# A change to a kernel

A Trainium2 kernel in Tile for eight cores. Each change is traced through the code before it is run; then its result is given, and at the end why.

## The inputs

From the reference program:

~~~python
kernel_name = 'mk_conv_preact_d2_conv_nchw256_c8e142'
~~~

The reference program's inputs, by name, type and shape, before any split over the cores:

~~~text
x: bfloat16 [8, 256, 96, 96]
L0_conv_w1: bfloat16 [256, 256]
L0_conv_b1: bfloat16 [256]
L0_conv_w2: bfloat16 [256, 256]
L0_conv_b2: bfloat16 [256]
L0_conv_w3: bfloat16 [256, 256]
L0_conv_b3: bfloat16 [256]
L0_conv_w_out: bfloat16 [256, 256]
L0_conv_temperature: bfloat16 [8, 1, 1]
L1_conv_Wq: bfloat16 [32, 256]
L1_conv_bq: bfloat16 [32]
L1_conv_Wk: bfloat16 [32, 256]
L1_conv_bk: bfloat16 [32]
L1_conv_Wv: bfloat16 [256, 256]
L1_conv_bv: bfloat16 [256]
~~~

## The kernel

This version passes the check below. Parts that the changes do not touch are left out, as marked.

~~~python
import math
import concourse.bass as bass
from concourse import mybir
from concourse.libnrt import PhysicalAddress, get_dma_mask_from_physical, logical_to_physical_core_id
from concourse.masks import make_block_diagonal, make_identity
AF = mybir.ActivationFunctionType
OP = mybir.AluOpType
AX = mybir.AxisListType
BF = mybir.dt.bfloat16
F32 = mybir.dt.float32
ET = mybir.EngineType
B, C, H, W = 8, 256, 96, 96
N = H * W
NC = 8
NS = N // NC
NT = NS // 128
NH = 3
TW = NS // NH
GN = 8 * N
RW = H // NC
BW = 1024 + 8
XW = 2 * RW * RW + 2 * RW
ZB = 2
LAND = 3
LAG = 7.0
QUEUE = 4
EARLY = 2
PI = math.pi
RANK = {"gath": -10000}
for kinds, rank in (
    ("hT hC hM hE hX xh", -160),
    ("c cT rs tb tab", 180),
    ("u s a", -70),
    ("z", -690),
    ("y x1", -550),
    ("ss sm sta", -160),
    ("xp xt", -45),
    ("gp var std nm Ws bp bqk kp h k", -380),
    ("kx kxm kxa", -430),
    ("kr kg ap at qn qp qT", 210),
    ("f o", -130),
    ("cred", -2000),
    ("done", 670),
):
    RANK.update((k, rank) for k in kinds.split())
GROUPS = [list(range(8))]
SYNC = mybir.DependencyInfo(mybir.DependencyClass.Sync, mybir.DependencyReason.DATA)
class Plan:
    def __init__(self, rings):
        self.size = dict(rings)
        self.ops = []
    def op(self, engine, us, fn, need=(), out=None, take=None, free=(), also=(), lag=0.2, table=None):
        takes = list(also) + ([(take, out)] if take else [])
        self.ops.append(dict(engine=engine, us=us, fn=fn, pri=100 * out[1] + RANK[out[0]], need=list(need), out=out, takes=takes, free=list(free), lag=lag, table=table))
    def emit(self):
        todo = sorted(range(len(self.ops)), key=lambda i: (self.ops[i]["pri"], i))
        at, idle, table, taken, gone = {}, {}, None, {r: [] for r in self.size}, {}
        now = 0.0
        def open_(ring, n):
            t, size = taken[ring], self.size[ring]
            return all(gone.get(t[j], 1e9) <= now for j in range(max(len(t) - size, 0), len(t) + n - size))
        while todo:
            picked = None
            for i in todo:
                o = self.ops[i]
                if idle.get(o["engine"], 0.0) > now or any(at.get(k, 1e9) > now for k in o["need"]):
                    continue
                rings = [r for r, _ in o["takes"]]
                if not all(open_(r, rings.count(r)) for r in set(rings)):
                    continue
                picked = i
                break
            if picked is None:
                now = min(t for t in (*idle.values(), *at.values(), *gone.values()) if t > now)
                continue
            o = self.ops[picked]
            todo.remove(picked)
            us = o["us"]
            if o["table"]:
                us += 1.28 if table != o["table"] else 0.0
                table = o["table"]
            for r, k in o["takes"]:
                taken[r].append(k)
            idle[o["engine"]] = now + us
            at[o["out"]] = now + us + o["lag"]
            for k in o["free"]:
                gone[k] = now + us + 0.1
            o["fn"]()
        self.length = now
def input_shard_spec():
    return {}
def kernel(tc, ins, outs):
# ... lines 93 to 95 left out
    PE, ACT, DVE, POOL, SP = nc.tensor, nc.scalar, nc.vector, nc.gpsimd, nc.sync
    pid_s = nc.sync.partition_id()
    pid_a = nc.scalar.partition_id()
    pid_v = nc.vector.partition_id()
    def bc(ap, shape):
        return ap.to_broadcast(shape)
    const = tc.sbuf_pool(name="const", bufs=1)
    with const as cp:
        bvr = cp.tile([1, 256], BF, name="bvr")
        xs = cp.tile([128, B, 2, NS], BF, name="xs")
        xh = cp.tile([128, B, 8, XW], BF, name="xh")
        gath = cp.tile([128, 8, BW], BF, name="gath")
        def rowsums(snd, f, ct, g):
            dst = snd[:, :, 288 + ct * RW + g:288 + ct * RW + g + 4]
            a, c = (bc(t.rearrange("p (u h) -> p u h", u=1), [128, 8, 4]) for t in (f[:, :, H], pre[:, g:g + 4]))
            DVE.tensor_tensor(dst, a, c, OP.mult)
        def shift(b, ps, cc, sem):
            def turn(g):
                p = ps([128, 4, 256], BF)
                for i in range(4):
                    for ct in range(2):
                        PE.transpose(p[:H, i, ct * 128:(ct + 1) * 128], in_=xs[:, b, ct, (g + i) * W:(g + i + 1) * W], identity=ident[:])
                xT = cp.tile([H, 4, 256], BF, name="xT", tag="xT", bufs=2)
                for i in (0, 2):
                    ACT.copy(xT[:, i:i + 2], p[:H, i:i + 2])
                return xT
            snd = cp.tile([128, 8, XW], BF, name="snd", tag="snd", bufs=2)
# ... lines 123 to 134 left out
            inc = cc.remote_dma_broadcast_einops(xh[:, b], snd[:], remote_sem=sem, rearrange="R p S f -> S p R f")
            cc.wait_inc(sem, inc, acquire=[xh[:, b]])
            yield
        psA = tc.psum_pool(name="psA", bufs=1)
        sbA = tc.sbuf_pool(name="sbA", bufs=1)
        pa = psA.__enter__()
        sa = sbA.__enter__()
        rows = sa.tile([1, 3 * 256 + 64 + 8], BF, name="rows")
        WO = sa.tile([128, 2, 256], BF, name="WO")
        WV = sa.tile([128, 2, 256], BF, name="WV")
        W1 = sa.tile([128, 2, 256], BF, name="W1")
        W2 = sa.tile([128, 2, 256], BF, name="W2")
        W3 = sa.tile([128, 2, 256], BF, name="W3")
        WQ = sa.tile([32, 256], BF, name="WQ")
        WK = sa.tile([32, 256], BF, name="WK")
        sbX = tc.sbuf_pool(name="sbX", bufs=1)
        sx_ = sbX.__enter__()
        X = sx_.tile([128, 2, H, W], BF, name="X")
# ... lines 153 to 156 left out
        def ld(r, eng):
            src = xb if eng is SP else xb2
            for j in range(2):
                eng.dma_start(out=X[:, j, r[0]:r[1], :], in_=src[:, j, r[0]:r[1], :])
        ld(lo[0], SP)
        ld(hi[0], ACT)
        for nm, t in (("L0_conv_w1", W1), ("L0_conv_w2", W2), ("L0_conv_w3", W3)):
# ... lines 164 to 166 left out
        for nm in ("L0_conv_b1", "L0_conv_b2", "L0_conv_b3", "L1_conv_bq", "L1_conv_bk"):
# ... lines 168 to 187 left out
        ident = cp.tile([128, 128], BF, name="ident")
        make_identity(nc, ident[:])
        nident = cp.tile([128, 128], BF, name="nident")
        DVE.tensor_scalar(nident[:], ident[:], -1.0, None, OP.mult)
        identf = sa.tile([128, 128], F32, name="identf")
        DVE.tensor_copy(identf[:], ident[:])
        ones = cp.tile([128, 128], BF, name="ones")
        DVE.memset(ones[:], 1.0)
        onesf = cp.tile([1, 1], F32, name="onesf")
        DVE.memset(onesf[:], 1.0)
        def tp(shape, dt=F32):
            return pa.tile(shape, dt, tag="tp", bufs=4, name="tp")
        W12T = sa.tile([128, 2, 512], BF, name="W12T")
        WOT = cp.tile([128, 2, 256], BF, name="WOT")
        WVT = cp.tile([128, 2, 256], BF, name="WVT")
        WQKT = cp.tile([128, 2, 64], BF, name="WQKT")
        def wtrans(src, dst, o0):
            p = tp([128, 2, 256], BF)
            for k in range(2):
                for m in range(2):
                    PE.transpose(p[:, k, m * 128:(m + 1) * 128], in_=src[:, m, k * 128:(k + 1) * 128], identity=ident[:])
            ACT.copy(dst[:, :, o0:o0 + 256], p[:])
        psG = tc.psum_pool(name="psG", bufs=1)
        pg = psG.__enter__()
        G = [pg.tile([128, 512], F32, name=f"G{i}", tag=f"G{i}") for i in range(4)]
        NEO = 4
        EOs = [sx_.tile([128, 2, 2, 258], BF, name=f"EO{i}") for i in range(NEO)]
        for t in EOs:
            POOL.memset(t[:, :, :, 256:258], 1.0)
        ez = sx_.tile([128, 2, 2, W], BF, name="ez")
        oz = sx_.tile([128, 2, 2, W], BF, name="oz")
        EH = sx_.tile([128, 2, 2, 258], BF, name="EH")
        chunks = [(i, min(i + 6, 48)) for i in range(1, 48, 6)]
        views = {}
        def evenodd(ck):
            if ck < len(chunks):
                h0, h1 = chunks[ck]
                nh = h1 - h0
                e = sx_.tile([128, 2, 6, W], BF, name="e", tag="e", bufs=2)
# ... lines 227 to 245 left out
        def turn2(i):
# ... lines 247 to 253 left out
            EO = EOs[i % NEO]
# ... lines 255 to 261 left out
        def gram(i):
            ck, two, _ = work[i]
            EO = lt = EOs[i % NEO]
# ... lines 265 to 267 left out
            for q, (_, n) in enumerate(two):
                st, last = i == 0 and q == 0, i + 1 == len(work) and q + 1 == len(two)
                l, r = lt[:, q], EO[:, q]
                PE.matmul(G[0][:, 0:257], lhsT=l[:n, 0, 0:128], rhs=r[:n, 0, 0:257], start=st, stop=last)
                PE.matmul(G[1][:, 0:129], lhsT=l[:n, 0, 128:256], rhs=r[:n, 0, 128:257], start=st, stop=last)
                PE.matmul(G[2][:, 0:256], lhsT=l[:n, 1, 0:128], rhs=r[:n, 1, 0:256], start=st, stop=last)
                PE.matmul(G[3][:, 0:128], lhsT=l[:n, 1, 128:256], rhs=r[:n, 1, 128:256], start=st, stop=last)
        with tc.manual_schedule(engines={ET.PE, ET.Activation, ET.DVE}):
            evenodd(0)
            evenodd(1)
            AHEAD = 2
# ... lines 279 to 281 left out
                    if work[i][2]:
                        evenodd(work[i][0] + 2)
                if i >= AHEAD:
                    gram(i - AHEAD)
        sbX.__exit__(None, None, None)
        wtrans(W1, W12T, 0)
        wtrans(W2, W12T, 256)
        g8 = cp.tile([128, 128], F32, name="g8")
        make_block_diagonal(nc, g8[:], 8)
        bd32 = cp.tile([128, 128], F32, name="bd32")
        make_block_diagonal(nc, bd32[:], 32)
        def itile(pool_, shape, name, pattern, base, mul, mask=None):
            ti = sa.tile(shape, mybir.dt.int32, name=name + "i")
            POOL.iota(ti[:], pattern=pattern, base=base, channel_multiplier=mul)
            if mask:
                DVE.tensor_scalar(ti[:], ti[:], mask, None, OP.bitwise_and)
            t = pool_.tile(shape, F32, name=name)
            DVE.tensor_copy(t[:], ti[:])
            return t
# ... lines 301 to 305 left out
        e0 = sa.tile([128, 128], F32, name="e0")
        DVE.tensor_scalar(e0[:], cyc[:], 0.0, 1.0 / 32, OP.is_equal, OP.mult)
        DVE.tensor_tensor(e0[:], e0[:], bd32[:], OP.mult)
        ang = sa.tile([128, 2, 128], F32, name="ang")
        pi_ = sa.tile([128, 128], mybir.dt.int32, name="pi_")
# ... lines 311 to 319 left out
        FC = sa.tile([128, 2, 128], BF, name="FC")
        DVE.scalar_tensor_tensor(FC[:], ang[:], 1.0 / 32, bc(bd32[:].rearrange("p (u d) -> p u d", u=1), [128, 2, 128]), OP.mult, OP.mult)
        sc_h = sa.tile([128, 2, H], F32, name="sc_h")
        scr = sa.tile([128, 2, H], F32, name="scr")
# ... lines 324 to 326 left out
        SEL = cp.tile([8, 4, 3, 8, 4], BF, name="SEL")
        sel = sa.tile([8, 4, H], BF, name="sel")
        r4i = sa.tile([8, 1], mybir.dt.int32, name="r4i")
        POOL.iota(r4i[:], pattern=[[1, 1]], base=0, channel_multiplier=1)
        DVE.tensor_scalar(r4i[:], r4i[:], 3, None, OP.bitwise_and)
        r4f = sa.tile([8, 5], F32, name="r4f")
# ... lines 333 to 335 left out
        selt = sa.tile([8, H], F32, name="selt")
# ... lines 337 to 340 left out
        hown = sa.tile([128, RW], F32, name="hown")
        DVE.tensor_copy(hown[:], hcol[:, bass.ds(pid_v * RW, RW)])
        DVE.tensor_scalar(hown[:], hown[:], 1e-3, None, OP.max)
        pre = cp.tile([128, RW], F32, name="pre")
        ACT.activation(pre[:], hown[:], AF.Sin, scale=PI / 96)
        DVE.tensor_scalar(pre[:], pre[:], 1.0 / 96, None, OP.mult)
        hp = sa.tile([RW, 1], F32, name="hp")
        DVE.tensor_copy(hp[:], hrow[:, bass.ds(pid_v * RW, 1)])
        DVE.tensor_scalar(hp[:], hp[:], 1e-3, None, OP.max)
        prp = sa.tile([RW, 1], F32, name="prp")
        ACT.activation(prp[:], hp[:], AF.Sin, scale=PI / 96)
        th = sa.tile([RW, 2, 2 * H - 1], F32, name="th")
# ... lines 353 to 358 left out
        tr = sa.tile([RW, 2 * H], BF, name="tr")
# ... lines 360 to 363 left out
        CT = cp.tile([H, RW, H + 1], BF, name="CT")
# ... lines 365 to 367 left out
        cols = cp.tile([128, 8], F32, name="cols")
        one1 = ones[0:1, 0:1]
        def col(dst, row_ap):
            PE.matmul(dst, lhsT=row_ap, rhs=one1, start=True, stop=True)
        rrow = sa.tile([1, 2, 4, 32], BF, name="rrow")
# ... lines 373 to 379 left out
        for i, nm in enumerate(("L1_conv_bq", "L1_conv_bk")):
            PE.matmul(cols_p[:, 320 + 32 * i:352 + 32 * i], lhsT=ones[0:1, :], rhs=rows[0:1, off[nm]:off[nm] + 32], start=True, stop=True)
        for ct in range(2):
# ... lines 383 to 386 left out
        b3c = sa.tile([128, 2], BF, name="b3c")
        DVE.tensor_copy(b3c[:], cols_p[:, 2:4])
        bqkb = cp.tile([128, 64], F32, name="bqkb")
        DVE.tensor_copy(bqkb[:], cols_p[:, 320:384])
        b2b = sa.tile([128, 64], F32, name="b2b")
        DVE.tensor_copy(b2b[:], cols_p[:, 64:128])
        st = sa.tile([128, 4], F32, name="st")
        junk = sa.tile([128, 128], F32, name="junk")
        dg = sa.tile([128, 4], F32, name="dg")
# ... lines 396 to 404 left out
        ur = sa.tile([1, 2, 256], F32, name="ur")
# ... lines 406 to 411 left out
        mom = sa.tile([128, 4], F32, name="mom")
        DVE.tensor_scalar(mom[:], gs[:, 0:4], 1.0 / GN, None, OP.mult)
        var = sa.tile([128, 2], F32, name="var")
# ... lines 415 to 418 left out
        s1 = sa.tile([128, 2], F32, name="s1")
        DVE.reciprocal(s1[:], var[:])
        dm = sa.tile([128, 2], F32, name="dm")
        DVE.scalar_tensor_tensor(dm[:], st[:, 0:2], 1.0 / N, mom[:, 0:2], OP.mult, OP.subtract)
        dmb = sa.tile([128, 2], BF, name="dmb")
        DVE.tensor_copy(dmb[:], dm[:])
        nm = sa.tile([128, 2, 2], BF, name="nm")
        DVE.tensor_scalar(nm[:, :, 0], mom[:, 0:2], -1.0, None, OP.mult)
        DVE.scalar_tensor_tensor(nm[:, :, 1], mom[:, 0:2], -1.0, nm[:, :, 0], OP.mult, OP.subtract)
        WsT = sa.tile([128, 2, 512], BF, name="WsT")
        for j in range(2):
            DVE.tensor_scalar(WsT[:, j], W12T[:, j], s1[:, j:j + 1], None, OP.mult)
        Qs = sa.tile([128, 384], F32, name="Qs")
        ACT.copy(Qs[:, 0:256], G[2][:, 0:256])
        ACT.copy(Qs[:, 256:384], G[3][:, 0:128])
        SR = sa.tile([128, 2, 2, 256], BF, name="SR")
# ... lines 435 to 444 left out
        prod = sa.tile([128, 2, 512], BF, name="prod")
# ... lines 446 to 454 left out
        T = sa.tile([128, 2, 256], BF, name="T")
        ACT.copy(T[:].rearrange("p a b -> p (a b)"), tp_[:])
        bp = tp([128, 512])
        for ct in range(2):
# ... lines 459 to 461 left out
        for ct, p0, cs, c0 in heads:
            for k in range(2):
                PE.matmul(bp[p0:p0 + 32, 256 + cs.start:256 + cs.stop], lhsT=bc(dmb[:, k:k + 1], [128, 32]), rhs=WsT[:, k, c0:c0 + 32], start=k == 0, stop=k == 1)
        be1 = sa.tile([128, 2], F32, name="be1")
        DVE.tensor_tensor(be1[:], bp[:, 0:2], cols[:, 0:2], OP.add)
        be2 = sa.tile([128, 64], F32, name="be2")
        DVE.tensor_tensor(be2[:], bp[:, 256:320], b2b[:], OP.add)
        nbe1 = sa.tile([128, 2], F32, name="nbe1")
        DVE.tensor_scalar(nbe1[:], be1[:], 2.0 * N, None, OP.mult)
        npp = tp([128, 512])
        for ct in range(2):
            for k in range(2):
                PE.matmul(npp[:, ct:ct + 1], lhsT=prod[:, k, ct * 128:(ct + 1) * 128], rhs=ones[:, 0:1], start=k == 0, stop=k == 1)
        for ct, p0, cs, c0 in heads:
            for k in range(2):
                PE.matmul(npp[p0:p0 + 32, 256 + cs.start:256 + cs.stop], lhsT=ones[:, 0:32], rhs=prod[:, k, c0:c0 + 32], start=k == 0, stop=k == 1)
        nq = sa.tile([128, 2], F32, name="nq")
# ... lines 479 to 481 left out
        nk = sa.tile([128, 64], F32, name="nk")
# ... lines 483 to 494 left out
        L = sa.tile([128, 2, 32], F32, name="L")
        mx = sa.tile([128, 2], F32, name="mx")
        sm = sa.tile([128, 2], F32, name="sm")
        A = sa.tile([128, 2, 128], BF, name="A")
        for ct, p0, cs, c0 in heads:
            for k in range(2):
                PE.matmul(qk[p0:p0 + 32, cs], lhsT=WsT[:, k, c0 - 256:c0 - 224], rhs=T[:, k, c0 - 256:c0 - 224], start=k == 0, stop=k == 1)
        for ct in range(2):
# ... lines 503 to 506 left out
        for ct in range(2):
# ... lines 508 to 510 left out
        for ct in range(2):
            DVE.scalar_tensor_tensor(A[:, ct].rearrange("p (u d) -> p u d", u=4), bc(L[:, ct:ct + 1], [128, 4, 32]), sm[:, ct:ct + 1], bd4, OP.mult, OP.mult)
        GT = sa.tile([128, 2, 2, 128], BF, name="GT")
        gp = tp([128, 2, 2, 128])
        for ct in range(2):
# ... lines 516 to 518 left out
        mine = sa.tile([128, BW], BF, name="mine")
        mineM = mine[:, 0:1024].rearrange("p (k m) -> p k m", k=2)
        cf = sa.tile([128, 4], F32, name="cf")
# ... lines 522 to 527 left out
        for q in range(4):
            sl = slice(q * 128, (q + 1) * 128)
            PE.matmul(c1p[:, q:q + 1], lhsT=GT[:, q // 2, q % 2], rhs=b3c[:, q // 2:q // 2 + 1], start=True, stop=False)
            for k in range(2):
                for z in range(2):
                    PE.matmul(c1p[:, q:q + 1], lhsT=mineM[:, k, sl], rhs=nm[:, k, z:z + 1], start=False, stop=k == 1 and z == 1)
        DVE.tensor_copy(cf[:], c1p[:, 0:4])
        DVE.tensor_copy(mine[:, 1024:1028], cf[:])
        DVE.tensor_tensor(mine[:, 1028:1032], cf[:], mine[:, 1024:1028], OP.subtract)
        with tc.collective(replica_groups=GROUPS, shared_outs=[gath[:]], sems=1) as cc:
            inc = cc.remote_dma_broadcast_einops(gath[:], mine[:], remote_sem=cc.sems[0], repeat="R p f -> S p R f")
            cc.wait_inc(cc.sems[0], inc, acquire=[gath[:]])
        wtrans(WO, WOT, 0)
        wtrans(WV, WVT, 0)
# ... lines 542 to 546 left out
        with tc.collective(replica_groups=GROUPS, shared_outs=[xh[:]], sems=EARLY, stream="x") as ccx:
            for b in range(EARLY):
                for _ in shift(b, lambda sh, dt: pS.tile(sh, dt, tag="sh", bufs=4, name="sh"), ccx, ccx.sems[b]):
                    pass
        psS.__exit__(None, None, None)
        psA.__exit__(None, None, None)
        sbA.__exit__(None, None, None)
        with tc.sbuf_pool(name="sbB", bufs=1) as sb, tc.psum_pool(name="psB", bufs=1) as pb:
            def sml(shape, dt=F32):
                return pb.tile(shape, dt, tag="ps", bufs=8, name="ps")
            def t_(name, shape, dt, bufs=2):
                return sb.tile(shape, dt, name=name, tag=name, bufs=bufs)
            stas = [sb.tile([128, 8, 4], F32, name=f"sta{i}") for i in range(4)]
            kxas = [sb.tile([128, 8, 128], BF, name=f"kxa{i}") for i in range(2)]
            lands = [sb.tile([128, 7, NS], BF, name=f"land{i}") for i in range(LAND)]
            shared = [t[:] for t in (*stas, *kxas, *lands, xh)]
            plan = Plan({"sml": 8, "t": 2, "z": ZB, "x1T": 2, "snd": 2, "xT": 2, "tab": 2, "rs": 2, "h": 1, "kxa": 2})
            op = plan.op
            op("NET", 6.0, lambda: None, out=("gath", 0))
            stores = []
            def store(dst, src):
                i = SP.dma_start(out=dst, in_=src, cond=(pid_s == 0)).ins
                if len(stores) >= QUEUE:
                    tc.add_manual_dep(i, stores[-QUEUE].name, SYNC, reason="short queue")
                stores.append(i)
            def shift_ops(b):
                d = {}
                def turn(g):
                    def pe():
                        d["p", g] = p = sml([128, 4, 256], BF)
                        d["xT", g] = cp.tile([H, 4, 256], BF, name="xT", tag="xT", bufs=2)
                        for i in range(4):
                            for ct in range(2):
                                PE.transpose(p[:H, i, ct * 128:(ct + 1) * 128], in_=xs[:, b, ct, (g + i) * W:(g + i + 1) * W], identity=ident[:])
                    def dve():
                        DVE.tensor_copy(d["xT", g][:], d["p", g][:H])
                    op("PE", 0.54, pe, out=("hT", b, g), take="sml", also=[("xT", ("hC", b, g))])
                    op("DVE", 0.6, dve, need=[("hT", b, g)], out=("hC", b, g), free=[("hT", b, g)])
                def mul(g, ct):
                    def pe():
                        if g == 0 and ct == 0:
                            d["snd"] = cp.tile([128, 8, XW], BF, name="snd", tag="snd", bufs=2)
                        d["f", g, ct] = f = sml([128, 4, 128])
                        for i in range(4):
                            PE.matmul(f[:, i, 0:H + 1], lhsT=d["xT", g][:, i, ct * 128:(ct + 1) * 128], rhs=CT[:, g + i], start=True, stop=True)
                    def act():
                        f = d["f", g, ct]
                        dst = d["snd"][:, :, ct * 144:(ct + 1) * 144].rearrange("p s (m h) -> p s m h", h=RW)[:, :, :, g:g + 4]
                        ACT.copy(dst.rearrange("p s m h -> p h s m"), f[:, :, H - 1::-1].rearrange("p h (s m) -> p h s m", s=8))
                    def dve():
                        rowsums(d["snd"], d["f", g, ct], ct, g)
                    op("PE", 0.21, pe, need=[("hC", b, g)], out=("hM", b, g, ct), take="sml", free=[("hC", b, g)] if ct else [],
                       also=[("snd", ("hS", b))] if g == 0 and ct == 0 else [])
                    op("ACT", 0.37, act, need=[("hM", b, g, ct)], out=("hE", b, g, ct))
                    op("DVE", 0.07, dve, need=[("hM", b, g, ct), ("hE", b, g, ct)], out=("hX", b, g, ct), free=[("hM", b, g, ct)])
                def send():
                    sem = cc.sems[4 * B + b]
                    inc = cc.remote_dma_broadcast_einops(xh[:, b], d["snd"][:], remote_sem=sem, rearrange="R p S f -> S p R f")
                    cc.wait_inc(sem, inc, acquire=[xh[:, b]])
                for g in range(0, RW, 4):
                    turn(g)
                for g in range(0, RW, 4):
                    for ct in range(2):
                        mul(g, ct)
                op("POOL", 0.5, send, need=[("hX", b, g, ct) for g in range(0, RW, 4) for ct in range(2)], out=("xh", b), lag=8.0, free=[("hS", b)])
            def sum_ops(b):
                d = {}
                gM = gath[:, b, 0:1024].rearrange("p (k m) -> p k m", k=2)
                x1 = xs[:, b]
                have = [("gath", 0)] + ([("xh", b)] if b >= EARLY else [])
                def c_pe():
                    d["cTp"] = sml([8, 128], BF)
                    PE.transpose(d["cTp"][:], in_=gath[:, b, 1024:1032], identity=ident[:])
                def c_dve():
                    d["cT"] = t_("cT", [8, 128], BF)
                    DVE.tensor_copy(d["cT"][:], d["cTp"][:])
                def sums_act():
                    d["rs"] = rs = t_("rs", [128, 2, 3, 8, 4], BF)
                    for k in range(2):
                        ACT.copy(rs[:, k], xh[:, b, :, 288 + RW * k:288 + RW * (k + 1)].rearrange("p r (j h) -> p j r h", j=3))
                def tab_pe():
                    d["tbp"] = tbp = sml([H, 4, 128])
                    for k in range(2):
                        PE.matmul(tbp[:].rearrange("p q c -> p (q c)"), lhsT=d["rs"][:, k].rearrange("p j r h -> p (j r h)"), rhs=gM[:, k], start=k == 0, stop=k == 1)
                    for q in range(4):
                        PE.matmul(tbp[:, q], lhsT=SEL[:, q].rearrange("p j r h -> p (j r h)"), rhs=d["cT"][:], start=False, stop=True, skip_group_check=True)
                def tab_dve():
                    d["tab"] = t_("tab", [H, 4, 128], BF)
                    DVE.tensor_copy(d["tab"][:], d["tbp"][:])
                op("PE", 0.1, c_pe, need=have, out=("c", b), take="sml", also=[("tab", ("tab", b))])
                op("DVE", 0.13, c_dve, need=[("c", b)], out=("cT", b), free=[("c", b)])
                op("ACT", 0.25, sums_act, need=have[1:], out=("rs", b), take="rs")
                op("PE", 0.8, tab_pe, need=[("cT", b), ("rs", b)], out=("tb", b), take="sml", free=[("rs", b)])
                op("DVE", 0.6, tab_dve, need=[("tb", b)], out=("tab", b), free=[("tb", b)])
                def unit(ct, ri):
                    q, m = 2 * ct + ri, 2 * ct + 1 - ri
                    def pe():
                        if q == 0:
                            d["z"] = t_("z", [128, 2, NS], BF, ZB)
                        if ri:
                            d["t", ct] = t_("t", [128, 1, NS], BF, 2)
                        for h in range(NH):
                            d["re", q, h] = re = sml([128, RW * 8, 4])
                            for k in range(2):
                                rhs = xh[:, b, :, k * 144:(k + 1) * 144].rearrange("p r (m h) -> p m r h", h=RW)[:, :, :, 4 * h:4 * h + 4]
                                PE.matmul(re[:].rearrange("p u h -> p (u h)"), lhsT=gM[:, k, m * 128:(m + 1) * 128], rhs=rhs, start=k == 0, stop=k == 1)
                        for h in range(NH):
                            g = slice(32 * h, 32 * h + 32)
                            one = (ident if ri else nident)[g, g].rearrange("p (o u) -> p o u", o=1)
                            PE.matmul(d["re", q, h][:].rearrange("p (m r) h -> p m (r h)", m=RW), lhsT=d["tab"][g, q], rhs=bc(one, [32, RW, 32]), start=False, stop=True, skip_group_check=True)
                    def evac(h):
                        def act():
                            dst = (d["t", ct][:, 0] if ri else d["z"][:, ct]).rearrange("p (u j h) -> p u j h", j=3, h=4)[:, :, h]
                            ACT.activation(dst, d["re", q, h][:], AF.Square)
                        op("ACT", 0.38, act, need=[("u", b, q)], out=("s", b, q, h), free=[("u", b, q, h)])
                    op("PE", 1.4, pe, need=[("tab", b)] + ([("u", b, q - 1)] if ri else []), out=("u", b, q), free=[("tab", b)] if q == 3 else [],
                       also=[("sml", ("u", b, q, h)) for h in range(NH)] + ([("t", ("t", b, ct))] if ri else []) + ([] if q else [("z", ("z", b))]))
                    for h in range(NH):
                        evac(h)
                def add(ct):
                    def pool():
                        z = d["z"][:, ct]
                        POOL.tensor_tensor(z, z, d["t", ct][:, 0], OP.add)
                    op("POOL", 1.3, pool, need=[("s", b, 2 * ct + r, h) for r in range(2) for h in range(NH)], out=("a", b, ct), free=[("t", b, ct)])
                def root():
                    ACT.activation(d["z"][:], d["z"][:], AF.Sqrt)
                for ct in range(2):
                    for ri in range(2):
                        unit(ct, ri)
                    add(ct)
                op("ACT", 2.1, root, need=[("a", b, 0), ("a", b, 1)], out=("z", b), table=3)
                def wout(ct, h):
                    cs = slice(h * TW, (h + 1) * TW)
                    def pe():
                        d["y", ct, h] = y = sml([128, TW])
                        for k in range(2):
                            PE.matmul(y[:], lhsT=WOT[:, k, ct * 128:(ct + 1) * 128], rhs=d["z"][:, k, cs], start=k == 0, stop=k == 1)
                    def dve():
                        if ct == 0 and h == 0:
                            d["stp"] = t_("stp", [128, 2, NH], F32)
                        x1h = x1[:, ct, cs]
                        DVE.scalar_tensor_tensor(x1h, d["y", ct, h][:], 1.0, x1h, OP.mult, OP.add, accum_out=d["stp"][:, ct, h:h + 1])
                    op("PE", 0.4, pe, need=[("z", b)], out=("y", b, ct, h), take="sml", free=[("z", b)] if ct and h == NH - 1 else [])
                    op("DVE", 0.47, dve, need=[("y", b, ct, h)] + ([("x1", b, 0, 0)] if ct or h else []), out=("x1", b, ct, h), free=[("y", b, ct, h)])
                def squares(ct):
                    def act():
                        if ct == 0:
                            d["stm"] = t_("stm", [128, 4], F32)
                        sq = t_("sq", [128, NS], BF, 1)
                        ACT.activation(sq[:], x1[:, ct], AF.Square, accum_out=d["stm"][:, 2 + ct:3 + ct])
                    op("ACT", 1.15, act, need=[("x1", b, ct, h) for h in range(NH)] + ([("ss", b, 0)] if ct else []), out=("ss", b, ct))
                def sums():
                    DVE.tensor_reduce(d["stm"][:, 0:2], d["stp"][:], AX.X, OP.add)
                for ct in range(2):
                    for h in range(NH):
                        wout(ct, h)
                    squares(ct)
                op("DVE", 0.07, sums, need=[("x1", b, c, h) for c in range(2) for h in range(NH)] + [("ss", b, 0)], out=("sm", b))
                def send():
                    sta = d["sta"] = stas[b % 4]
                    inc = cc.remote_dma_broadcast_einops(sta[:], d["stm"][:], remote_sem=cc.sems[b], repeat="R p f -> S p R f")
                    cc.wait_inc(cc.sems[b], inc, acquire=[sta[:]])
                op("POOL", 0.1, send, need=[("ss", b, 0), ("ss", b, 1), ("sm", b)], out=("sta", b), lag=LAG)
                def turn(g):
                    def pe():
                        d["xp", g] = p = sml([128, 3, 256], BF)
                        if g == 0:
                            d["x1T"] = t_("x1T", [128, NT, 256], BF, 2)
                        for q in range(3):
                            n0 = g * 384 + q * 128
                            for ct in range(2):
                                PE.transpose(p[:, q, ct * 128:(ct + 1) * 128], in_=x1[:, ct, n0:n0 + 128], identity=ident[:])
                    def dve():
                        DVE.tensor_copy(d["x1T"][:, g * 3:g * 3 + 3], d["xp", g][:])
                    op("PE", 0.4, pe, need=[("x1", b, c, g) for c in range(2)] + ([("xp", b, 0)] if g else []), out=("xp", b, g), take="sml",
                       also=[("x1T", ("x1T", b))] if g == 0 else [])
                    op("DVE", 0.47, dve, need=[("xp", b, g)] + ([("xt", b, g - 1)] if g else []), out=("xt", b, g), free=[("xp", b, g)])
                for g in range(3):
                    turn(g)
                def gp_pe():
                    d["gp"] = gp = sml([128, 32])
                    PE.matmul(gp[:], lhsT=g8[:], rhs=d["sta"][:].rearrange("p r f -> p (r f)"), start=True, stop=True)
                def gp_dve():
                    gp = d["gp"]
                    mom = t_("mom", [128, 4], F32)
                    DVE.tensor_reduce(mom[:], gp[:].rearrange("p (r f) -> p f r", f=4), AX.X, OP.add)
                    DVE.tensor_scalar(mom[:], mom[:], 1.0 / GN, None, OP.mult)
                    d["var"] = var = t_("var", [128, 2], F32)
                    DVE.tensor_tensor(var[:], mom[:, 0:2], mom[:, 0:2], OP.mult)
                    DVE.tensor_tensor(var[:], mom[:, 2:4], var[:], OP.subtract)
                    DVE.tensor_scalar(var[:], var[:], 0.0, 1e-5, OP.max, OP.add)
                    d["mom"] = mom
                def std_act():
                    d["std"] = t_("std", [128, 2], F32)
                    ACT.activation(d["std"][:], d["var"][:], AF.Sqrt)
                def nm_dve():
                    d["nmf"] = nmf = t_("nmf", [128, 2], F32)
                    DVE.tensor_scalar(nmf[:], d["mom"][:, 0:2], -1.0, None, OP.mult)
                    d["nm"] = nm = t_("nm", [128, 2, 2], BF)
                    DVE.tensor_copy(nm[:, :, 0], nmf[:])
                    DVE.tensor_tensor(nm[:, :, 1], nmf[:], nm[:, :, 0], OP.subtract)
                def ws_dve():
                    d["sc"] = t_("sc", [128, 2], F32, 3)
                    DVE.reciprocal(d["sc"][:], d["std"][:])
                    d["Ws"] = Ws = t_("Ws", [128, 2, 64], BF)
                    for k in range(2):
                        DVE.tensor_scalar(Ws[:, k], WQKT[:, k], d["sc"][:, k:k + 1], None, OP.mult)
# ... lines 754 to 758 left out
                def bp_pe():
                    d["bp"] = bp = sml([128, 64])
                    for k in range(2):
                        for z in range(2):
                            PE.matmul(bp[:], lhsT=bc(d["nm"][:, k, z:z + 1], [128, 128]), rhs=d["Ws"][:, k], start=k == 0 and z == 0, stop=k == 1 and z == 1)
                def bp_dve():
                    d["bqk"] = bqk = t_("bqk", [128, 1, 64], F32)
                    DVE.tensor_tensor(bqk[:, 0], d["bp"][:], bqkb[:], OP.add)
                op("PE", 0.15, bp_pe, need=[("Ws", b), ("nm", b)], out=("bp", b), take="sml")
                op("DVE", 0.1, bp_dve, need=[("bp", b)], out=("bqk", b), free=[("bp", b)])
                def qk(g, n0, n1):
                    def pe():
                        if g == 0:
                            d["h"] = t_("h", [128, NT, 64], F32, 1)
                        d["kp", g] = kp = sml([128, n1 - n0, 64])
                        for n in range(n0, n1):
                            for k in range(2):
                                PE.matmul(kp[:, n - n0], lhsT=x1[:, k, n * 128:(n + 1) * 128], rhs=d["Ws"][:, k], start=k == 0, stop=k == 1)
                    def dve():
                        DVE.tensor_tensor(d["h"][:, n0:n1], d["kp", g][:], bc(d["bqk"][:], [128, n1 - n0, 64]), OP.add)
                    op("PE", 0.034 * 2 * (n1 - n0), pe, need=[("Ws", b)] + ([("kp", b, 0)] if g else []), out=("kp", b, g), take="sml",
                       also=[] if g else [("h", ("h", b))])
                    op("DVE", 0.42 - 0.06 * g, dve, need=[("kp", b, g), ("bqk", b)] + ([("h", b, 0)] if g else []), out=("h", b, g), free=[("kp", b, g)])
                qk(0, 0, 5)
                qk(1, 5, 9)
                def soft():
                    d["qk"] = t_("qk", [128, NT, 64], BF, 3)
                    ACT.activation(d["qk"][:], d["h"][:], AF.Softplus)
                op("ACT", 0.65, soft, need=[("h", b, 0), ("h", b, 1)], out=("k", b), free=[("h", b)], table=24)
                def kx_pe():
                    d["kx"] = kx = sml([128, 3, 32])
                    for g in range(3):
                        for n in range(NT):
                            lt = ones[:] if g == 2 else d["x1T"][:, n, g * 128:(g + 1) * 128]
                            PE.matmul(kx[:, g], lhsT=lt, rhs=d["qk"][:, n, 32:64], start=n == 0, stop=n == NT - 1)
                def kx_dve():
                    kx = d["kx"]
                    ks = t_("ks", [128, 32], F32)
                    DVE.tensor_copy(ks[:], kx[:, 2])
                    d["kxm"] = kxm = t_("kxm", [128, 4, 32], BF)
                    for ct in range(2):
                        DVE.scalar_tensor_tensor(kxm[:, ct], ks[:], d["nmf"][:, ct:ct + 1], kx[:, ct], OP.mult, OP.add)
                    DVE.tensor_copy(kxm[:, 2], ks[:])
                    DVE.tensor_tensor(kxm[:, 3], ks[:], kxm[:, 2], OP.subtract)
                def kx_send():
                    d["kxa"] = kxa = kxas[b % 2]
                    inc = cc.remote_dma_broadcast_einops(kxa[:], d["kxm"][:].rearrange("p a b -> p (a b)"), remote_sem=cc.sems[B + b], repeat="R p f -> S p R f")
                    cc.wait_inc(cc.sems[B + b], inc, acquire=[kxa[:]])
                op("PE", 0.72, kx_pe, need=[("k", b)] + [("xt", b, g) for g in range(3)], out=("kx", b), take="sml", free=[("x1T", b)])
                op("DVE", 0.65, kx_dve, need=[("kx", b)], out=("kxm", b), free=[("kx", b)])
                op("POOL", 0.1, kx_send, need=[("kxm", b)], out=("kxa", b), lag=LAG, take="kxa")
                def kr_pe():
                    d["kr"] = kr = sml([128, 128])
                    for r in range(8):
                        PE.matmul(kr[:], lhsT=ident[:], rhs=d["kxa"][:, r], start=r == 0, stop=r == 7)
                def kr_dve():
                    kr = d["kr"]
                    d["kse"] = kse = t_("kse", [128, 1, 32], F32)
                    DVE.tensor_scalar(kse[:, 0], kr[:, 96:128], 1e-6, None, OP.add)
                    DVE.tensor_tensor(kse[:, 0], kse[:, 0], kr[:, 64:96], OP.add)
                    ksl = t_("ksl", [1, 1, 32], F32)
                    DVE.tensor_copy(ksl[:, 0], kr[0:1, 96:128])
                    d["ksb"] = ksb = t_("ksb", [1, 3, 32], BF)
                    DVE.tensor_tensor(ksb[:], bc(ksl[:], [1, 3, 32]), bc(kr[0:1, 64:96].rearrange("p (u d) -> p u d", u=1), [1, 3, 32]), OP.add)
                    d["kg"] = kg = t_("kg", [128, 2, 3, 32], BF)
                    for ct in range(2):
                        src = kr[:, ct * 32:(ct + 1) * 32].rearrange("p (u d) -> p u d", u=1)
                        DVE.tensor_scalar(kg[:, ct], bc(src, [128, 3, 32]), d["sc"][:, ct:ct + 1], None, OP.mult)
                op("PE", 0.53, kr_pe, need=[("kxa", b)], out=("kr", b), take="sml", free=[("kxa", b)])
                op("DVE", 1.05, kr_dve, need=[("kr", b)], out=("kg", b), free=[("kr", b)])
                def at_pe():
                    d["ap"] = ap_ = sml([96, 256])
                    for k in range(2):
                        PE.matmul(ap_[:], lhsT=d["kg"][:, k].rearrange("p a b -> p (a b)"), rhs=WVT[:, k], start=k == 0, stop=False)
                    PE.matmul(ap_[:], lhsT=d["ksb"][:].rearrange("p a b -> p (a b)"), rhs=bvr[:], start=False, stop=True)
                def at_act():
                    d["at4"] = at4 = t_("at4", [96, 256], BF)
                    ACT.copy(at4[:], d["ap"][:])
                op("PE", 0.4, at_pe, need=[("kg", b)], out=("ap", b), take="sml")
                op("ACT", 0.26, at_act, need=[("ap", b)], out=("at", b), free=[("ap", b)])
                def dn_dve():
                    q = d["qk"][:, :, 0:32]
                    w = t_("w", [128, NT, 32], F32, 1)
                    DVE.tensor_tensor(w[:], q, bc(d["kse"][:], [128, NT, 32]), OP.mult)
                    rd = t_("rd", [128, NT, 1], F32)
                    DVE.tensor_reduce(rd[:, :, 0], w[:], AX.X, OP.add)
                    DVE.reciprocal(rd[:], rd[:])
                    d["qn"] = qn = t_("qn", [128, NT, 32], BF)
                    DVE.tensor_tensor(qn[:], q, bc(rd[:], [128, NT, 32]), OP.mult)
                def qt_pe():
                    d["qp"] = qp = sml([96, 3, 128], BF)
                    for i in range(3):
                        PE.transpose(qp[:, i], in_=d["qn"][:, 3 * i:3 * i + 3].rearrange("p n d -> p (n d)"), identity=ident[:])
                def qt_act():
                    d["qT"] = qT = t_("qT", [96, 3, 128], BF)
                    ACT.copy(qT[:], d["qp"][:])
                op("DVE", 1.25, dn_dve, need=[("kg", b)], out=("qn", b))
                op("PE", 0.2, qt_pe, need=[("qn", b)], out=("qp", b), take="sml")
                op("ACT", 0.4, qt_act, need=[("qp", b)], out=("qT", b), free=[("qp", b)])
                def fin(ct):
                    def pe():
                        for h in range(NH):
                            ps_ = slice(32 * h, 32 * h + 32)
                            d["fo", ct, h] = f = sml([128, TW])
                            PE.matmul(f[:], lhsT=d["at4"][ps_, ct * 128:(ct + 1) * 128], rhs=d["qT"][ps_].rearrange("p i n -> p (i n)"), start=True, stop=True)
                    def evac(h):
                        def dve():
                            x1h = x1[:, ct].rearrange("p (i j n) -> p j i n", i=3, j=3)[:, h]
                            DVE.tensor_tensor(x1h, d["fo", ct, h][:].rearrange("p (i n) -> p i n", i=3), x1h, OP.add)
                        op("DVE", 0.47, dve, need=[("f", b, ct)], out=("o", b, ct, h), free=[("f", b, ct, h)])
                    op("PE", 0.25, pe, need=[("at", b), ("qT", b)], out=("f", b, ct), also=[("sml", ("f", b, ct, h)) for h in range(NH)])
                    for h in range(NH):
                        evac(h)
                def deliver(ct):
                    i = 2 * b + ct
                    land = lands[i % LAND]
                    def credit():
                        d["free", ct] = cc.remote_sem_update_broadcast(cc.sems[5 * B + 1 + i], release=[land[:]]).ins.remote_sem_inc()
                    def send():
                        if i >= LAND:
                            cc.wait_inc(cc.sems[5 * B + 1 + i], d["free", ct], acquire_for_writing=[land[:]], block_collective=True)
                        sem, sent = cc.sems[2 * B + i], cc.sems[5 * B]
                        for arm in tc.SwitchCoreId([ET.Pool], n=256):
                            me = arm.logical % 8
                            if me == 0:
                                cc.wait_inc(sem, 3 * 16 + 4 * 8, acquire=[land[:]])
                                continue
                            root = logical_to_physical_core_id(arm.logical - me, arm.node_id_4)
                            to = PhysicalAddress.from_phys(root % 128)
                            mask = get_dma_mask_from_physical(arm.pa.phys, root)
                            cc.remote_dma(
                                land[:, me - 1], x1[:, ct], remote_sem=sem, local_sem=sent,
                                pid=to.pnc, routing_id=to.rid, dma_engine_mask=mask,
                            )
                            if i + 1 == 2 * B:
                                cc.wait_inc(sent, 2 * B * mask.bit_count(), block_collective=True)
                        ob = out[b].rearrange("(j c) h w -> c j (h w)", j=2)[:, ct]
                        store(ob[:, 0:NS], x1[:, ct])
                        for r in range(7):
                            store(ob[:, (r + 1) * NS:(r + 2) * NS], land[:, r])
                    if ct and b + 2 < B:
                        behind = [("ss", b + 2, 0), ("ss", b + 2, 1), ("sm", b + 2)]
                    else:
                        behind = [("kxm", b + 1)] if b + 1 < B else []
                    op("POOL", 1.0, send, need=[("o", b, ct, h) for h in range(NH)] + behind + ([("cred", b, ct)] if i >= LAND else []), out=("done", b, ct))
                    if i >= LAND:
                        op("POOL", 0.3, credit, need=[("done", (i - 1) // 2, (i - 1) % 2)], out=("cred", b, ct), lag=LAG)
                for ct in range(2):
                    fin(ct)
                    deliver(ct)
            with tc.collective(replica_groups=GROUPS, shared_outs=shared, sems=7 * B + 1) as cc, tc.manual_schedule(engines={ET.PE, ET.Activation, ET.DVE}):
                for b in range(EARLY, B):
                    shift_ops(b)
                for b in range(B):
                    sum_ops(b)
                plan.emit()
~~~

## The check

Each version is built for the chip and then run in the instruction-level simulator with its race detector on. The run must end, and the outputs must be finite and agree with the reference within bounds. A version can fail by a data race, a semaphore race, a deadlock, NaN or inf, wrong values, a read of memory that it has not written, or a refusal by the build. The simulator fills memory that was never written with NaN and refuses most reads of bytes that still belong to an earlier tile. Tile gives a tile its slot at its first write; tiles of one tag take their slots in the order in which the code first writes them, while other ready work may be reordered; a deadlock over slots is found when the kernel is built.

## Change 1, to the kernel above

~~~diff
--- before.py
+++ after.py
@@ -21,7 +21,7 @@
 BW = 1024 + 8
 XW = 2 * RW * RW + 2 * RW
 ZB = 2
-LAND = 3
+PLACE = (0, 1, 2, 3, 0, 1, 2, 3, 0, 1, 4, 2, 3, 0, 1, 4)
 LAG = 7.0
 QUEUE = 4
 EARLY = 2
@@ -558,7 +558,9 @@
                 return sb.tile(shape, dt, name=name, tag=name, bufs=bufs)
             stas = [sb.tile([128, 8, 4], F32, name=f"sta{i}") for i in range(4)]
             kxas = [sb.tile([128, 8, 128], BF, name=f"kxa{i}") for i in range(2)]
-            lands = [sb.tile([128, 7, NS], BF, name=f"land{i}") for i in range(LAND)]
+            lands = [sb.tile([128, 7, NS], BF, name=f"land{i}") for i in range(3)]
+            spare = [xh[:, o:o + 4].rearrange("p b r x -> p (b r x)")[:, 0:7 * NS].rearrange("p (r n) -> p r n", n=NS) for o in (0, 4)]
+            places = [lands[i][:] for i in range(3)] + spare
             shared = [t[:] for t in (*stas, *kxas, *lands, xh)]
             plan = Plan({"sml": 8, "t": 2, "z": ZB, "x1T": 2, "snd": 2, "xT": 2, "tab": 2, "rs": 2, "h": 1, "kxa": 2})
             op = plan.op
@@ -667,7 +669,7 @@
                     def pool():
                         z = d["z"][:, ct]
                         POOL.tensor_tensor(z, z, d["t", ct][:, 0], OP.add)
-                    op("POOL", 1.3, pool, need=[("s", b, 2 * ct + r, h) for r in range(2) for h in range(NH)], out=("a", b, ct), free=[("t", b, ct)])
+                    op("POOL", 2.35, pool, need=[("s", b, 2 * ct + r, h) for r in range(2) for h in range(NH)], out=("a", b, ct), free=[("t", b, ct)])
                 def root():
                     ACT.activation(d["z"][:], d["z"][:], AF.Sqrt)
                 for ct in range(2):
@@ -871,17 +873,17 @@
                         evac(h)
                 def deliver(ct):
                     i = 2 * b + ct
-                    land = lands[i % LAND]
+                    land = places[PLACE[i]]
                     def credit():
-                        d["free", ct] = cc.remote_sem_update_broadcast(cc.sems[5 * B + 1 + i], release=[land[:]]).ins.remote_sem_inc()
+                        d["free", ct] = cc.remote_sem_update_broadcast(cc.sems[5 * B + 1 + i], release=[land]).ins.remote_sem_inc()
                     def send():
-                        if i >= LAND:
-                            cc.wait_inc(cc.sems[5 * B + 1 + i], d["free", ct], acquire_for_writing=[land[:]], block_collective=True)
+                        if i >= 3:
+                            cc.wait_inc(cc.sems[5 * B + 1 + i], d["free", ct], acquire_for_writing=[land], block_collective=True)
                         sem, sent = cc.sems[2 * B + i], cc.sems[5 * B]
                         for arm in tc.SwitchCoreId([ET.Pool], n=256):
                             me = arm.logical % 8
                             if me == 0:
-                                cc.wait_inc(sem, 3 * 16 + 4 * 8, acquire=[land[:]])
+                                cc.wait_inc(sem, 3 * 16 + 4 * 8, acquire=[land])
                                 continue
                             root = logical_to_physical_core_id(arm.logical - me, arm.node_id_4)
                             to = PhysicalAddress.from_phys(root % 128)
@@ -900,9 +902,10 @@
                         behind = [("ss", b + 2, 0), ("ss", b + 2, 1), ("sm", b + 2)]
                     else:
                         behind = [("kxm", b + 1)] if b + 1 < B else []
-                    op("POOL", 1.0, send, need=[("o", b, ct, h) for h in range(NH)] + behind + ([("cred", b, ct)] if i >= LAND else []), out=("done", b, ct))
-                    if i >= LAND:
-                        op("POOL", 0.3, credit, need=[("done", (i - 1) // 2, (i - 1) % 2)], out=("cred", b, ct), lag=LAG)
+                    op("POOL", 1.0, send, need=[("o", b, ct, h) for h in range(NH)] + behind + ([("cred", b, ct)] if i >= 3 else []), out=("done", b, ct))
+                    if i >= 3:
+                        last = {3: [("u", 3, 3)], 4: [("u", 7, 3)]}.get(PLACE[i], []) if PLACE[i] not in PLACE[:i] else []
+                        op("POOL", 0.3, credit, need=[("done", (i - 2) // 2, (i - 2) % 2)] + last, out=("cred", b, ct), lag=LAG)
                 for ct in range(2):
                     fin(ct)
                     deliver(ct)
~~~

### Trace

1. The diff, hunk by hunk.
 - `LAND = 3` becomes a 16-entry `PLACE`, one landing place per delivery i = 2b + ct.
 - `lands` keeps three tiles. `spare` adds two views of `xh` (batches 0–3 and 4–7), and `places` holds all five.
 - The planned time of the POOL add goes from 1.3 to 2.35, which changes the emission order only.
 - `land`, `release`, `acquire_for_writing` and `acquire` now use an AP instead of `land[:]`.
 - The credit needs `done(i-2)` instead of `done(i-1)`, plus `("u",3,3)` or `("u",7,3)` on the first use of place 3 or 4.

2. Shapes of the spare views. NS = 9216/8 = 1152 and RW = 12, so XW = 2·144 + 24 = 312. Four batches of `xh` hold 4·8·312 = 9984 elements per partition, contiguous. `[:, 0:7 * NS]` takes 8064, which ends inside the fourth batch (3·2496 = 7488). The view becomes [128, 7, 1152]. `land[:, me - 1]` with me = 1..7 and `land[:, r]` with r = 0..6 stay inside it. Offsets are whole bf16 elements, partitions come from dim 0, and bf16 goes to bf16. No SBUF is added. `xh` is already in `shared`.

3. Is every place free when reused? Walking `PLACE`, the previous users are: i=4←0, 5←1, 6←2, 7←3, 8←4, 9←5, 11←6, 12←7, 13←8, 14←9, 15←10. Places 0, 1 and 2 are first used at i = 0, 1, 2 without credit, as `if i >= 3` allows. Places 3 and 4 are first used at i = 3 and 10, with credit. `last` gives `("u",3,3)` at i=3, `("u",7,3)` at i=10, and an empty list elsewhere. Both keys exist (q = 2·1+1).

4. `done(i)` needs `cred(i)`, which needs `done(i-2)`, so even and odd deliveries now form separate chains. Reuse within one parity (5←1, 7←3, 8←4, 9←5, 6←2) is ordered by the chain; for 4←0, where `done(2)` needs no credit, `done(0)` has the smaller pri (670 against 770). Cross-parity reuse needs care: 11←6, 12←7, 13←8, 14←9, 15←10.
 - For i=11: `cred(11)` needs `done(9)`, which waits for `o(4,1,·)` and `ss(6,·)`. `done(6)` needs `kxm(4)` and `o(3,0)`. `kxm(4)` precedes `o(4,·)` by data, and `done(6)` has the smaller pri (970 against 1070).
 - i=12 needs `done(10)`, held behind `u(7,3)` and `kxm(6)`; `done(7)` asks for `ss(5)`, `sm(5)`, `o(3,1)` and `cred(7)`. i=13 and i=14 have similar distances.
 - For i=15: `cred(15)` needs `done(13)`, which needs `kxm(7)`. With T the end of `u(7,3)`, `cred(10)` (rank −2000) goes out at about T and `done(10)` is ready near T+8. `kxm(7)` must pass `s`, `a` (2.35), `z`, `y`, `x1`, `ss`, a 7 µs `sta` lag and the softplus, so it comes past T+20. `done(10)` is emitted first.
 Once the earlier store is emitted, `release=[land]` waits for its reads.

5. Are all reads of `xh` batches 0–3 emitted before `cred(3)`? Readers are `sums_act` and the matmuls of `u(b,q)`. `rs(b)` precedes `tb`, `tab` and `u`. Within a batch, `u(b,1)` needs `u(b,0)` and `u(b,3)` needs `u(b,2)`; for the rest, among ops that are ready and have their slots, the smaller index goes first at equal pri. Can `u(3,3)` overtake `u(2,3)`? `u(3,0)` may slip into a 0.2 lag gap, but `u(2,3)` and `u(3,3)` each take one `t` slot and three `sml` slots, and the smaller pri is chosen first. `u(2,2)` takes no `t` and beats `u(3,2)`. So `u(2,3)` is emitted first, and earlier batches likewise. The same holds for `u(7,3)` over batches 4–6.

6. Who else writes those bytes? Remote broadcasts to `xh[:, b]` are waited for with `acquire=[xh[:, b]]`; for b ≥ 2 `c` and `rs` need `("xh", b)`, and batches 0 and 1 were acquired in `ccx`. The root's credit follows its matmuls, and those follow the acquires. Every sender waits on the credit with `acquire_for_writing=[land]`. Broadcasts of batches 4–7 do not touch spare 0, and all of them are acquired before `u(7,3)`. Non-root cores get no landing data.

7. Could the new needs form a cycle? `done(1,1)` already needs `ss(3,·)`, which follows `u(3,3)`. `done(5,0)` now waits for `u(7,3)`. `u(7,·)` needs `tab(7)`, a `z` slot freed by `y(5,1,2)`, `t` slots freed by `a`, and `sml` slots. None is released by a `done`. All cores emit one common order and each credit precedes its wait, so the POOL waits are met.

8. The last `wait_inc(sent, 2 * B * mask.bit_count())` sits in delivery 15. Can `done(15)` be emitted before `done(14)`, now that `cred(15)` no longer needs `done(14)`? That order would hang. `done(12)` and `done(13)` both wait on `kxm(7)`; `done(12)` has the lower index at the same pri, and its credit at T+8 plus lag is in by then. Credits 14 and 15 then both leave near T+24 to T+25 and land by about T+32. `o(7,·)` needs `kxa(7)` (another 7 µs after `kxm(7)`), `kr`, `kg`, `qn`, `qT` and `f`, near T+36. `o(7,0,·)` comes before `o(7,1,·)`, and the tie in pri goes to the lower index. `done(14)` is emitted first, by estimate.

9. Does the shifted schedule expose `stas` or `kxas`, which carry no credit? A peer's `kxa(b+2)` must follow this core's `kr(b)`. `kr(b)` comes roughly 22 µs after `x1(b)`, while one batch takes about 16 µs on PE or ACT, so `sta(b+2)` is usually sent later. At the start, where work runs ahead, `kg(0)` still precedes `kxm(1)` on DVE, and the peer waits for `kxa(1)`. The slower planned add only spaces batches out. `stas` has four slots and far more distance. These are estimates of a greedy plan, so some risk remains.

10. Semaphores. Credit i uses index 5B+1+i, at most 56, within `sems=7 * B + 1` = 57. Each credit has its own semaphore, and `d["free", ct]` is set before its send because send needs `cred`. The landing wait 3·16+4·8 is unchanged. No printed line still uses `LAND`.

11. Weighing. The riskiest new access is the remote write into `xh[:, 0:4]` and `xh[:, 4:8]`. It is closed by `need=[("done", ...)] + last` with `release=[land]`, since `u(3,3)` and `u(7,3)` are the last readers. What remains is schedule-dependent: the order of `done(14)` and `done(15)`, and the uncredited buffers. Both come out in order by estimate. The forecast is a pass.

Verdict before the run: it passes the check (chance of passing: 80 in 100).

### Result

The version failed with a data race.

~~~text
concourse.bass_interp.WorkerRaceCondition: Worker process crashed during simulation: 1 (exit code 1), 2 (exit code 1), 3 (exit code 1), 4 (exit code 1), 6 (exit code 1), 7 (exit code 1), 8 (exit code 1)
Worker 1 raised bass_rust.RaceCondition: Multi-core race on kxa1_1182: prior op issued by core 7, current op issued by core 7 (detected on core 0)
WRITE(kxa1_1182) without proper synchronization with prior op WRITE(kxa1_1182) that updates collective_16_88 to 8, but this WRITE only waited on collective_16_88 >= 0.
Prior Instruction I-5648 :  PL RemoteDMABroadcastHostgenTriggerAnt wait:S[DVE_88]>=502 out=[dt.bfloat16@kxa1_1182_set:[[1024, 128], [1, 1024]]] in=[dt.bfloat16@kxm_5616_set:[[128, 128], [1, 128]]] contiguous_bytes=256 remote_sem=117 remote_sem_name=collective_16_88 local_sem_update=SyncUpdate(sync_type='semaphore', id=172, ant_name='DMAHOSTGEN2_88', update_mode='sem-add-imm', update_value=16, update_reg=None) src_stride_d=0 src_stride_i=262144 src_stride_j=0 dst_stride_s=256 dst_stride_i=262144 dst_stride_j=0 dim_i=128 dim_j=1 dst_shared=False cce=0 cce_dtype=0 replica_group_size=8 port_peer_o [cut]
Current Instruction I-7041 :  PL RemoteDMABroadcastHostgenTriggerAnt wait:S[DVE_88]>=576 out=[dt.bfloat16@kxa1_1182_set:[[1024, 128], [1, 1024]]] in=[dt.bfloat16@kxm_7027_set:[[128, 128], [1, 128]]] contiguous_bytes=256 remote_sem=119 remote_sem_name=collective_18_88 local_sem_update=SyncUpdate(sync_type='semaphore', id=172, ant_name='DMAHOSTGEN2_88', update_mode='sem-add-imm', update_value=16, update_reg=None) src_stride_d=0 src_stride_i=262144 src_stride_j=0 dst_stride_s=256 dst_stride_i=262144 dst_stride_j=0 dim_i=128 dim_j=1 dst_shared=False cce=0 cce_dtype=0 replica_group_size=8 port_peer [cut]
Prior Instruction Traceback:
File "kernel.py", line 917, in kernel
plan.emit()
File "kernel.py", line 88, in emit
o["fn"]()
File "kernel.py", line 807, in kx_send
inc = cc.remote_dma_broadcast_einops(kxa[:], d[
~~~

## Trying a fix

Two pushes from core 7 into core 0's `kxa1` are unordered. `collective_16` and `collective_18` are two batches apart on one `kxas[b % 2]`, likely batches 5 and 7. The `kxa` ring orders only a core's own `kr(b-2)` before its own send. A peer learns that core 0 finished `kr(b-2)` only if core 0's `sta(b)` follows it: `sta(b)`, `gp`, `Ws`, `kxm(b)`, send. No need imposes that, and step 9 merely estimated it. The planned 2.35 and the new credit needs moved the greedy order; which of them tipped it the print does not show. A repair must place `kg(b-2)`, which reads `kr(b-2)`, before `sm(b)` on DVE. A need on the Pool `sta` send would add no real wait. The same need also orders `stas` reuse.

~~~diff
--- before.py
+++ after.py
@@ -704,5 +704,5 @@
                         wout(ct, h)
                     squares(ct)
-                op("DVE", 0.07, sums, need=[("x1", b, c, h) for c in range(2) for h in range(NH)] + [("ss", b, 0)], out=("sm", b))
+                op("DVE", 0.07, sums, need=[("x1", b, c, h) for c in range(2) for h in range(NH)] + [("ss", b, 0)] + ([("kg", b - 2)] if b >= 2 else []), out=("sm", b))
                 def send():
                     sta = d["sta"] = stas[b % 4]
~~~

Every `sta(b)` send now waits on a DVE count behind `kg(b-2)`, so each peer's `kxm(b)` follows all reads of `kxa(b-2)`. No need cycle arises, since `kg(b-2)` depends on nothing of batch b. The risks are `sm(b)` slipping past `x1(b+2)`, which would lock the two `stp` slots, and a later fault hidden so far in place 4 or in the order of `done(14)` and `done(15)`. The first has wide margin; a pass is likely. Chance of passing: 77 in 100.

The patched version passed the check.

The patched version passed, so the need of `("kg", b - 2)` on `sm` cures the fault for the check. It gives up sending `sta(b)` ahead of `kg(b-2)`. Not every word holds: "only if core 0's `sta(b)` follows it" forgets `kxa(b-1)`, which could carry the news too, so "A repair must place" is too strong as well: a need that completes another chain of waits would also do. Batches 5 and 7 assume no collective in left-out lines. The order of `done(14)` and `done(15)` still rests on the plan, and the version was not run on a chip.

## Why change 1 failed

The rule comes from the message: a remote write must have waited for the earlier one's count. The declared `cc.wait_inc` on `kxa` holds this core's own accesses to the acquired buffer; by itself it tells a sender nothing about the receiver. Before the change likely only the emission order supplied the link. Without it no wait orders the two pushes, and nothing printed shows core 0 lagging far enough to lose data.

On a chip. Not only the checker objects to this: by the code no wait holds core 7's later push until core 0's `kr` has read `kxa1`, so on a chip the result can be wrong if core 0 lags far enough (not run).

The trace in hindsight. Step 9 reached the right place and closed it wrongly. It asked whether the new schedule exposes `kxas`, which "carry no credit", then answered with "roughly 22 µs after `x1(b)`" and "usually sent later". It let planned times stand for the order of remote writes, and it asserted without working through the plan that "`kg(0)` still precedes `kxm(1)`". It added that "the peer waits for `kxa(1)`", but the reader that waits is the peer's `kr(1)`, and no `need` puts that `kr(1)` before the peer's `kxa(2)`. The phrase "the slower planned add only spaces batches out" was also untested.

The needs and ranks could have been read off instead. `kxm(b+1)` needs only `kx(b+1)`, and in the failing version `sm(b+2)` needs only the `x1` and `ss` of its own batch. The ranks even favour the wrong order: `kxm(6)` has 170 and `sm(7)` 540, against 710 for `kg(5)`.

Step 11 then ranked the `xh` landing as riskiest and left the uncredited buffers to an estimate. The message does not accuse the landing that steps 2 to 6 examine, and the patched version passed with that landing in place. Step 8's ordering is also an estimate, but it is not this failure.

To carry over. When a change alters planned times or needs in a kernel whose remote buffers are reused without credit, trace for each reuse a chain of waits from the receiver's read back to the sender's next push; a local ring slot or an estimate in microseconds does not supply it.
